# A change to a kernel

A Trainium2 kernel in raw Bass. Each change is traced through the code before it is run; then its result is given, and at the end why.

## The inputs

From the reference program:

~~~python
kernel_name = 'mk_vit_tower_cls_d1_tok_img256_3e24b0'
~~~

The reference program's inputs, by name, type and shape:

~~~text
x: float32 [32, 256, 64, 64]
cls_tok: float32 [1, 1, 256]
L0_tok_ln_q_w: float32 [256]
L0_tok_ln_q_b: float32 [256]
L0_tok_Wq: float32 [256, 256]
L0_tok_ln_kv_w: float32 [256]
L0_tok_ln_kv_b: float32 [256]
L0_tok_Wkv: float32 [512, 256]
L0_tok_proj_w: float32 [256, 256]
L0_tok_proj_b: float32 [256]
L0_attn_W_ih: float32 [256, 256]
L0_attn_W_hh: float32 [256, 256]
L0_attn_b_ih: float32 [256]
L0_attn_b_hh: float32 [256]
L0_ffn_router_w: float32 [8, 256]
L0_ffn_w1: float32 [8, 256, 256]
L0_ffn_b1: float32 [8, 256]
L0_ffn_w2: float32 [8, 256, 256]
L0_ffn_b2: float32 [8, 256]
~~~

## The kernel

This version passes the check below. Parts that the changes do not touch are left out, as marked.

~~~python
from contextlib import ExitStack
import concourse.bass as bass
from concourse import mybir
P = 128
F32 = mybir.dt.float32
F16 = mybir.dt.float16
ALU = mybir.AluOpType
ACT = mybir.ActivationFunctionType
X = mybir.AxisListType.X
B, C, IMG, STRIDE = 32, 256, 64, 4
HEADS, E = 8, 8
NPIX = STRIDE * STRIDE
D = C // HEADS
CC = C // P
TOKS = (IMG // STRIDE) ** 2
UNITS = B * TOKS // P
# ... lines 17 to 28 left out
T_ALL = UNITS + 1
SIZES = [31, 23, 11]
GROUPS = range(len(SIZES))
FIRST = [sum(SIZES[:g]) for g in GROUPS]
WIDE = 2 * P
TILES = [(2 * P * n + E * (WIDE - 1)) // WIDE for n in SIZES]
TILES_ALL = sum(TILES)
NT, NMAX = max(TILES), max(SIZES)
# ... lines 37 to 39 left out
class Turn:
    width = 1
    def __init__(self, j, k):
        self.j, self.k = j, k
        self.two = k % 2
    def count(self, per, plus):
        return self.j * (self.width * per) + (self.k * per + plus)
class Unit(Turn):
    width = XBUF
    def __init__(self, j, k):
        super().__init__(j, k)
        self.x = k % XBUF
        self.c = k % XC
    def before(self, n=1):
        return Unit(self.j, self.k - n)
def wait(eng, sem, unit, per, plus):
    v = unit.count(per, plus)
    if isinstance(v, int) and v <= 0:
        return
    eng.wait_ge(sem, v)
def wait_all(eng, waits):
    values = [(sem, unit.count(per, plus)) for sem, unit, per, plus in waits]
    for _, v in values:
        eng.compute_val(v)
    for sem, v in values:
# ... lines 65 to 76 stand in the diff
    first = FIRST[0] + SIZES[0] + 4 + 8
    return [t for t in (2 * (k - first), 2 * (k - first) + 1) if 0 <= t < SIZES[0]]
def vit_tower(nc, xc_in, xp_in, cls_tok, ln_q_w, ln_q_b, wqT, ln_kv_w, ln_kv_w_col, ln_kv_b, wk, wvT, projT, proj_b,
# ... lines 80 to 82 left out
    xs_dram = [nc.dram_tensor(f"xs{g}_dram", [TILES[g] * WIDE, C], F32, kind="Internal").ap() for g in GROUPS]
    ys_dram = [nc.dram_tensor(f"ys{g}_dram", [TILES[g] * WIDE, C], F32, kind="Internal").ap() for g in GROUPS]
    ctx = ExitStack()
    with ctx:
# ... lines 87 to 90 left out
        ident = sb("ident", [P, P])
# ... lines 92 to 102 left out
        rw_s = sb("rw_s", [P, CC, E])
        tokT = sb("tokT", [P, CC, P])
        tok = [sb(f"tok{i}", [P, C]) for i in range(2)]
# ... lines 106 to 115 left out
        lg_all = sb("lg_all", [P, T_ALL, E])
# ... lines 117 to 125 left out
        slot_u = [sb(f"slot{i}", [P, T_ALL], mybir.dt.uint32) for i in range(2)]
        etab = [sb(f"etab{g}", [P, TILES[g]], mybir.dt.int32) for g in GROUPS]
# ... lines 128 to 185 left out
        xnT = sa("xnT", [P, CC, P + 1])
        hT = [sa(f"hT{i}", [P, CC, P + 1]) for i in range(2)]
        zero = sa("zero", [P, C])
# ... lines 189 to 194 stand in the diff
            p_sum p_rec p_done pt_ps pd_done z_ps z_done zt_ps zT_done a_ps aT_done pj_ps h_done h_stat h_var h_ve_done h_rs_done
            xn_done nt_ps xnT_done h_ps hT_done ht_ps h2_done clsH_done
            zero_set cls_turned e_stat e_var e_ve e_rs tok_done base_done et_ps tokT_done lg_ps lg_done
            tri_done ones_set route le_done oh_done rk_ps rk_done slots_done tab etab_done w_hi w_lo""".split()
# ... lines 199 to 202 left out
        clear = [sem(f"rows{g}_clear") for g in GROUPS]
# ... lines 204 to 223 left out
        def unit_number(eng, u, ahead=0):
            n = u.j * XBUF + (u.k + ahead)
            return n if isinstance(n, int) else eng.snap(n, min_val=0, max_val=UNITS - 1)
        def wait_xc(eng, u):
            eng.wait_ge(xc_sem[u.c], XPARTS * 16 * (u.k // XC + 1))
        def wait_xp(eng, u):
            eng.wait_ge(xp_sem[u.x], XPARTS * (u.j * 16 + (u.k // XBUF + 1) * 16))
# ... lines 231 to 246 left out
        def route_norm(dve, t):
# ... lines 248 to 252 left out
            dve.tensor_scalar(tok[t % 2][:, :], h2[t % 2][:, :], emv[:, 0:1], ers[:, 0:1], ALU.subtract,
                              ALU.mult).then_inc(s["tok_done"], 1)
        def cls_out(dve, bank):
            dve.wait_ge(s["cls_turned"], 1)
            dve.wait_ge(base_out[0], 16 * UNITS // 2)
            dve.tensor_tensor(h2[0][0:B, :], bank[0:B, 0:C], cls_row[:, :], ALU.add).then_inc(s["h2_done"], 1)
        def route_scale(pool, t):
            pool.wait_ge(s["e_ve"], t + 1)
            pool.tensor_tensor(ers[:, :], eve[:, :], half_neg[:, 0:1], ALU.pow).then_inc(s["e_rs"], 1)
# ... lines 262 to 282 stand in the diff
            pe.wait_ge(s["h2_done"], UNITS)
# ... lines 284 to 296 stand in the diff
        def keep_row(sp, t):
            sp.wait_ge(s["tok_done"], t + 1)
            sp.dma_start(rows_dram[t], tok[t % 2][:, :]).then_inc(row_out[t % 2], 16)
        x_in = xp_sem + xc_sem + [sem(f"x{i}_in") for i in range(XT - XBUF - XC)]
        x_before = [XPARTS * 16 * len(range(i, UNITS, XBUF)) for i in range(XBUF)]
        x_before += [XPARTS * 16 * len(range(i, UNITS, XC)) for i in range(XC)] + [0] * (XT - XBUF - XC)
# ... lines 303 to 305 left out
        def row_ready(eng, t):
            for p in range(2):
                eng.wait_ge(row_out[p], 16 * len(range(p, FIRST[group_of(t)] + SIZES[group_of(t)], 2)))
        def load_row(sp, t, xrow=xrow, xrow_in=xrow_in, sent=sent, first=0):
# ... lines 310 to 314 left out
        def scatter(pool, t, xrow=xrow, xrow_in=xrow_in, sent=sent, first=0):
            g = group_of(t)
            i, q = (t - first) % len(xrow), (t - first) // len(xrow)
            n = B if t == UNITS else P
            pool.wait_ge(s["slots_done"], g + 1)
            pool.wait_ge(clear[g], 16 * ((2 * TILES[g] + 2) // 3))
            pool.wait_ge(xrow_in[i], 16 * (q + 1))
            for k in range(2):
                pool.indirect_dma_start(xs_dram[g], bass.IndirectOffsetOnAxis(ap=slot_u[k][0:n, t:t + 1], axis=0),
                                        xrow[i][0:n, :], None).then_inc(sent[i], 16)
        def chain_views(g):
            n = SIZES[g]
# ... lines 327 to 331 left out
        def route_exp(act, g):
            n, S, T = chain_views(g)
            act.wait_ge(s["route"], ROUTE * g + 2)
            act.activation(S["le"], S["ls"], ACT.Exp).then_inc(s["le_done"], 1)
        def route_ranks(pe, g, bank):
            n = SIZES[g]
            o = bank[:, 256:256 + (n + 1) * E]
            ahead = lambda i: oh16[:, i, :].unsqueeze(1).to_broadcast([P, n - i, E])
            pe.wait_ge(s["oh_done"], g + 1)
            pe.matmul(o[:, 0:E], tri16[:, :], oh16[:, 0, :], start=True, stop=True)
            pe.matmul(o[:, E:(n + 1) * E], ones16[:, :], ahead(0), start=True, stop=False)
            pe.matmul(o[:, E:n * E], tri16[:, :], oh16[:, 1:n, :].rearrange("p n e -> p (n e)"), start=False, stop=False)
            for i in range(1, n):
                last = pe.matmul(o[:, (i + 1) * E:(n + 1) * E], ones16[:, :], ahead(i), start=False, stop=(i == n - 1))
            last.then_inc(s["rk_ps"], 1)
        def ranks_out(act, g, bank):
            n = (SIZES[g] + 1) * E
            act.wait_ge(s["rk_ps"], g + 1)
            act.activation(ranks_s[:, 0:n], bank[:, 256:256 + n], ACT.Copy).then_inc(s["rk_done"], 1)
        def route_piece(dve, g, part):
            n, S, T = chain_views(g)
            a, b = FIRST[g], FIRST[g] + n
            over = lambda v: v.unsqueeze(2).to_broadcast([P, n, E])
            io = iota8[:, :].unsqueeze(1).to_broadcast([P, n, E])
            done = [ROUTE * g + PARTS[part]]
# ... lines 357 to 367 left out
            if part == 0:
                dve.wait_ge(s["lg_done"], b)
                lg = lg_all[:, a:b, :]
# ... lines 371 to 393 left out
            if part == 5:
                dve.wait_ge(s["rk_done"], g + 1)
# ... lines 396 to 402 left out
            if part == 6:
# ... lines 404 to 410 left out
            assert done[0] == ROUTE * g + PARTS[part + 1], (part, done[0] - ROUTE * g)
            if part == 7:
# ... lines 413 to 429 left out
        def _(sp):
            row_of = lambda a, n: a.partition_broadcast(n)
            loads = [(ident[:, :], ident_in), (spread[:, :], spread_in), (fold[:, :], fold_in),
# ... lines 433 to 444 left out
                     (rw_s[:, :, :], routerT.rearrange("(c p) e -> p c e", p=P)),
# ... lines 446 to 459 left out
            pieces = [(g, q, min(q + 3, 2 * TILES[g])) for g in GROUPS for q in range(0, 2 * TILES[g], 3)]
            sp.wait_ge(s["zero_set"], 1)
            def clear_rows(sp, n):
# ... lines 463 to 469 stand in the diff
                for q in scatter_now(u.k):
                    load_row(sp, q)
                if mid and v.k + XC < UNITS:
                    wait(sp, s["s_ps"], v, 1, 1)
                    load_xc(sp, v.c, v.k + XC)
                if u.k == UNITS - 1:
                    sp.wait_ge(s["s_ps"], UNITS - 2)
                    for e in range(E):
                        sp.dma_start(w1_in_s[:, e, :, :], w1[e].rearrange("(c p) n -> p c n", p=P)).then_inc(w1_in, 16)
                if u.k == UNITS:
# ... lines 480 to 485 stand in the diff
                if u.k == UNITS + 2:
                    sp.wait_ge(s["s_ps"], UNITS)
                    for q in range(RX):
# ... lines 489 to 497 stand in the diff
            pool.memset(zero[:, :], 0.0).then_inc(s["zero_set"], 1)
            pool.memset(ones16[:, :], 1.0).then_inc(s["ones_set"], 1)
            pool.memset(avg, 1.0 / C).then_inc(s["mem_set"], 1)
# ... lines 501 to 508 left out
            def mean_scale(pool, u):
                wait(pool, s["q_ve_done"], u, 1, 1)
                pool.tensor_tensor(q_rs[:, :], q_ve[:, :], half_neg[:, 0:1], ALU.pow).then_inc(s["q_rs_done"], 1)
            def mean_base(pool, u):
                wait(pool, s["rT_done"], u, 1, 1)
                if isinstance(u.j, int) and u.j * XBUF + u.k == 0:
                    pool.wait_ge(s["w_ready"], 2)
                wait(pool, s["h_done"], u, 1, -3)
                pool.tensor_tensor(rc[u.x][:, :], rT[:, :], cvec[:, :], ALU.add).then_inc(s["rc_done"], 1)
            def pixel_scale(pool, u):
# ... lines 519 to 527 left out
                pool.tensor_tensor(rs_own[u.two][:, :, :], rs_px[:, :].unsqueeze(2).to_broadcast([P, G, TS]),
                                   own[:, :].unsqueeze(1).to_broadcast([P, G, TS]), ALU.mult).then_inc(s["own_done"], 1)
            def token_scale(pool, w):
                wait(pool, s["h_ve_done"], w, 1, 1)
                pool.tensor_tensor(h_rs[:, :], h_ve[:, :], half_neg[:, 0:1], ALU.pow).then_inc(s["h_rs_done"], 1)
            def keep_cls(pool, z):
# ... lines 534 to 555 stand in the diff
        def _(act):
            act.wait_ge(s["consts_in"], 16 * (NCONST + 1))
            act.wait_ge(s["mem_set"], 6)
# ... lines 559 to 561 left out
            act.activation(vb_col, FB[:, 0:CC], ACT.Copy).then_inc(s["prep_act"], 1)
            act.activation(qb_col[:, :], FB[:, 8:8 + CC], ACT.Copy).then_inc(s["prep_act"], 1)
            act.wait_ge(s["cls_pe"], 1)
            act.activation(xnT[:, :, P:P + 1], SB[:, 0:CC * B].rearrange("p (c b) -> p c b", b=B)[:, :, 0:1],
                           ACT.Copy).then_inc(s["w_ready"], 1)
            def mean_out(act, u):
                wait(act, s["rT_ps"], u, 1, 1)
                wait(act, s["rc_done"], u, 1, 0)
                wait(act, s["rn_done"], u, 1, 0)
                act.activation(rT[:, :], FB[:, 0:C], ACT.Copy).then_inc(s["rT_done"], 1)
            def rn_out(act, u):
                wait(act, s["rn_ps"], u, 1, 1)
                act.activation(rnT[:, :, :].rearrange("p c t -> p (c t)"), FB[:, 0:C], ACT.Copy).then_inc(s["rnT_done"], 1)
            def q_out(act, u):
                wait(act, s["q_ps"], u, 1, 1)
                for m in range(CC):
                    act.activation(qT[:, m, :], FB[:, m * P:(m + 1) * P], ACT.Identity, bias=qb_col[:, m:m + 1]).then_inc(s["qT_done"], 1)
            def u_out(act, u):
                wait(act, s["u_ps"], u, 1, 1)
                wait(act, s["s_ps"], u, 1, -1)
                uv = u_s[u.two][:, :, :, :, :].rearrange("p c g (m k) t -> p k m (c g) t", k=4)
                for k in range(4):
                    act.activation(uv[:, k, :, :, :], BIG[k][:, :].rearrange("p (m a t) -> p m a t", m=CC, t=TS),
                                   ACT.Copy).then_inc(s["u_done"], 1)
            def rep_out(act, u):
                wait(act, s["rep_ps"], u, 1, 1)
                wait(act, s["sc_done"], u, 1, 0)
                act.activation(rs_rep[:, :], SB[:, 0:P], ACT.Copy).then_inc(s["rep_done"], 1)
# ... lines 590 to 592 left out
            def z_out(act, v, fills):
                for f in fills:
                    r, half = f % 2, f // 2
                    wait(act, s["z_ps"], v, 2, half + 1)
                    act.activation(z_s[:, r, 2 * half:2 * half + 2, :].rearrange("p a c -> p (a c)"), BIG[2 * r + half][:, :],
                                   ACT.Copy).then_inc(s["z_done"], 1)
            def zT_out(act, w, f):
                r, c = f // 2, f % 2
                wait(act, s["zt_ps"], w, 4, f + 1)
                act.activation(zT[:, c, :, :].rearrange("p h (a r t) -> p r h a t", r=2, t=TS)[:, r, :, :, :],
                               BIG[f][:, :].rearrange("p (a h t) -> p h a t", h=HEADS, t=TS), ACT.Copy).then_inc(s["zT_done"], 1)
            def a_out(act, w):
                wait(act, s["a_ps"], w, 1, 1)
                act.activation(aT[:, :, :].rearrange("p c t -> p (c t)"), AB[:, 0:C], ACT.Copy, scale=C ** 0.5).then_inc(s["aT_done"], 1)
            def xn_out(act, z):
                wait(act, s["nt_ps"], z, 1, 1)
                wait(act, s["h_ps"], z, 1, 0)
                act.activation(xnT[:, :, 0:P], RB[:, 0:C].rearrange("p (c t) -> p c t", t=P), ACT.Copy).then_inc(s["xnT_done"], 1)
            def hidden(act, z):
                wait(act, s["h_ps"], z, 1, 1)
                n = P + 1 if z.two == 0 else P
                if z.two == 0:
                    b = z.j * HALVES + z.k // HALVES
                    if not (isinstance(b, int) and b == 0):
                        act.wait_ge(s["clsH_done"], b)
                for m in range(CC):
                    act.activation(hT[z.two][:, m, 0:n], RB[:, m * 256:m * 256 + n], ACT.Tanh,
                                   bias=rnn_b[:, m:m + 1]).then_inc(s["hT_done"], 1)
            def weights_high(act, k):
                if k == 0:
                    act.wait_ge(s["z_ps"], 2 * (UNITS - 3))
                    act.wait_ge(w1_in, 16 * E)
                if k == 2:
                    act.wait_ge(s["z_ps"], 2 * (UNITS - 2))
                    act.wait_ge(w2_in, 16 * E)
# ... lines 628 to 673 stand in the diff
        @block.tensor
        def _(pe):
            mm = pe.matmul
            pe.wait_ge(s["consts_in"], 16 * (NCONST + 1))
            pe.wait_ge(s["mem_set"], 6)
            for m in range(CC):
                for c in range(CC):
                    last = mm(FB[:, m:m + 1], raw_v[:, c, m * P:(m + 1) * P], lkv_b[:, c:c + 1],
                              start=(c == 0), stop=(c == CC - 1))
            last.then_inc(s["prep_pe"], 1)
            for m in range(CC):
                for c in range(CC):
                    last = mm(FB[:, 8 + m:9 + m], raw_q[:, c, m * P:(m + 1) * P], lq_b[:, c:c + 1],
# ... lines 687 to 689 left out
            for c in range(CC):
                last = mm(AB[:, 0:C], avg, sv[:, c, :], start=(c == 0), stop=(c == CC - 1))
            last.then_inc(s["prep_pe"], 1)
            pe.wait_ge(s["prep_dve"], 6)
            for c in range(CC):
                last = mm(RB[:, 0:C], vb_rep[:, c, :], pj_s[:, c, :], start=(c == 0), stop=(c == CC - 1))
            last.then_inc(s["prep_pe"], 1)
            pe.wait_ge(s["cls_dve"], 4)
            for c in range(CC):
                last = pe.transpose(SB[:, c * B:(c + 1) * B], cxn[:, c * P:(c + 1) * P], ident[0:B, 0:B])
            last.then_inc(s["cls_pe"], 1)
            pe.wait_ge(s["w_ready"], 2)
            pe.wait_ge(s["tri_done"], 1)
            pe.wait_ge(s["ones_set"], 1)
# ... lines 704 to 713 stand in the diff
                                  start=(q == 0), stop=(q == 3))
                last.then_inc(s["rT_ps"], 1)
            def turn_rn(pe, u):
                wait(pe, s["rn_done"], u, 1, 1)
                for c in range(CC):
                    last = pe.transpose(FB[:, c * P:(c + 1) * P], rn[:, c * P:(c + 1) * P], ident[:, :])
                last.then_inc(s["rn_ps"], 1)
            def queries(pe, u):
                wait(pe, s["rnT_done"], u, 1, 1)
                for m in range(CC):
                    for c in range(CC):
                        last = mm(FB[:, m * P:(m + 1) * P], wq_s[:, c, m * P:(m + 1) * P], rnT[:, c, :],
                                  start=(c == 0), stop=(c == CC - 1))
                last.then_inc(s["q_ps"], 1)
            def project(pe, u, back):
                wait(pe, s["qT_done"], u, 2, 2)
                if back:
# ... lines 731 to 737 left out
            def turn_rs(pe, u):
                wait(pe, s["wide_done"], u, 1, 1)
                wait(pe, s["pd_done"], u, 1, 0)
                pe.transpose(SB[:, 0:P], rs_wide[:, :, :].rearrange("p g h -> p (g h)"), ident[:, :]).then_inc(s["rep_ps"], 1)
            def score(pe, u, half):
# ... lines 743 to 746 left out
                for n in (2 * half, 2 * half + 1):
                    for r in range(2):
                        for c in range(CC):
                            for k in range(4):
                                g = 2 * (4 * n + k) + r
                                last = mm(SB[32 * k:32 * k + 32, (2 * n + r) * SUB:(2 * n + r + 1) * SUB],
                                          u_s[u.two][:, c, g, :, :].rearrange("p h t -> p (h t)"),
# ... lines 754 to 756 left out
            def fold_patches(pe, v):
                wait(pe, s["s_masked"], v, 1, 1)
                for n in range(4):
                    last = mm(SB[32 * n:32 * n + 32, 0:P], pick[:, :], sm[:, 2 * n:2 * n + 2, :].rearrange("p r n -> p (r n)"),
                              start=True, stop=True)
                last.then_inc(s["c_ps"], 1)
            def turn_p(pe, v):
                wait(pe, s["p_done"], v, 1, 1)
                pe.transpose(SB[:, 0:P], pr[:, :, :].rearrange("p t n -> p (t n)"), ident[:, :]).then_inc(s["pt_ps"], 1)
            def weigh(pe, v, front, half):
                if half == 0:
                    wait(pe, s["pd_done"], v, 1, 1)
                    if front:
# ... lines 770 to 780 left out
            def turn_z(pe, w, f):
                r, c = f // 2, f % 2
                wait(pe, s["z_done"], w, 4, 3 + r)
                for n in range(4):
                    last = pe.transpose(BIG[f][:, n * P:(n + 1) * P], z_s[:, r, n, c * P:(c + 1) * P], ident[:, :])
                last.then_inc(s["zt_ps"], 1)
            def values(pe, w):
                wait(pe, s["zT_done"], w, 4, 4)
                wait(pe, s["h_done"], w, 1, 0)
                for hh in range(2):
                    for c in range(CC):
                        for k in range(4):
                            h = 4 * hh + k
                            last = mm(AB[32 * k:32 * k + 32, hh * P:(hh + 1) * P], wv_s[:, c, h * D:(h + 1) * D], zT[:, c, h, :],
                                      start=(c == 0), stop=(c == CC - 1))
                last.then_inc(s["a_ps"], 1)
            def project_out(pe, w):
                wait(pe, s["aT_done"], w, 1, 1)
                for c in range(CC):
                    last = mm(AB[:, 0:C], aT[:, c, :], pj_s[:, c, :], start=(c == 0), stop=(c == CC - 1))
                last.then_inc(s["pj_ps"], 1)
            def turn_xn(pe, z):
                wait(pe, s["xn_done"], z, 1, 1)
                wait(pe, s["h2_done"], z, 1, 0)
                for c in range(CC):
                    last = pe.transpose(RB[:, c * P:(c + 1) * P], xn[:, c * P:(c + 1) * P], ident[:, :])
                last.then_inc(s["nt_ps"], 1)
            def recur(pe, z, m):
                n = P + 1 if z.two == 0 else P
                o = RB[:, m * 256:m * 256 + n]
                if m == 0:
                    wait(pe, s["xnT_done"], z, 1, 1)
                for c in range(CC):
                    mm(o, hh_s[:, c, m * P:(m + 1) * P], hT[z.two][:, c, 0:n], start=(c == 0), stop=False)
                for c in range(CC):
                    last = mm(o, ih_s[:, c, m * P:(m + 1) * P], xnT[:, c, 0:n], start=False, stop=(c == CC - 1))
                if m == CC - 1:
                    last.then_inc(s["h_ps"], 1)
            def turn_h(pe, z):
                wait(pe, s["hT_done"], z, 2, 2)
# ... lines 821 to 875 stand in the diff
            n = [0]
            def chain(ins):
                n[0] += 1
# ... lines 879 to 892 left out
            for c in range(CC):
                chain(dve.tensor_scalar(vb_rep[:, c, :], ident[:, :], 0.0, vb_col[:, c:c + 1], ALU.mult, ALU.add))
# ... lines 895 to 899 left out
            for c in range(CC):
                chain(dve.tensor_tensor(wv_s[:, c, :], sv[:, c, :], AB[:, 0:C], ALU.subtract))
            dve.tensor_copy(tri16[:, :], tri32).then_inc(s["tri_done"], 1)
            dve.tensor_tensor(cvec[:, :], RB[:, 0:C], projb_row, ALU.add).then_inc(s["w_ready"], 1)
            def stats(dve, u, pairs):
                for j in pairs:
                    if j == 0:
                        wait_xp(dve, u)
                        wait(dve, s["px_ve_done"], u, 1, 0)
                    dve.bn_stats(st[:, j, :], xp[u.x][:, 2 * j:2 * j + 2, :].rearrange("p i c -> p c i")).then_inc(s["st_done"], 1)
# ... lines 910 to 913 left out
            def mean_stats(dve, u):
                wait(dve, s["rn_done"], u, 1, 0)
                wait(dve, s["rT_done"], u, 1, 1)
                dve.bn_stats(qst[:, :], rT[:, :]).then_inc(s["q_stat"], 1)
                wait(dve, s["q_stat"], u, 1, 1)
                dve.memset(held[:, :], 0.0)
                dve.bn_aggr(qmv[:, :], qst[:, :]).then_inc(s["q_var"], 1)
                wait(dve, s["q_var"], u, 1, 1)
                dve.tensor_scalar(q_ve[:, :], qmv[:, 1:2], EPS, None, ALU.add).then_inc(s["q_ve_done"], 1)
            def mean_norm(dve, u):
                wait(dve, s["q_rs_done"], u, 1, 1)
                wait(dve, s["rn_ps"], u, 1, 0)
                dve.tensor_scalar(rn[:, :], rT[:, :], qmv[:, 0:1], q_rs[:, 0:1], ALU.subtract, ALU.mult).then_inc(s["rn_done"], 1)
            def unmask(dve, v):
                wait(dve, s["s_ps"], v, 1, 1)
                dve.tensor_tensor(sm[:, :, :], SB[:, :].rearrange("p (a n) -> p a n", n=SUB),
                                  fold[:, :].unsqueeze(1).to_broadcast([P, SUBS // 4, SUB]), ALU.mult).then_inc(s["s_masked"], 1)
            def logits_in(dve, v):
                wait(dve, s["c_ps"], v, 1, 1)
                wait(dve, s["rep_done"], v, 1, 1)
                dve.tensor_tensor(sc[:, :, :].rearrange("p t n -> p (t n)"), SB[:, 0:P], rs_rep[:, :], ALU.mult).then_inc(s["sc_done"], 1)
                wait(dve, s["sc_done"], v, 1, 1)
                dve.tensor_reduce(mx[:, :], sc[:, :, :], X, ALU.max).then_inc(s["c_max"], 1)
                wait(dve, s["c_max"], v, 1, 1)
                dve.tensor_tensor(sc[:, :, :], sc[:, :, :], mx[:, :].unsqueeze(2).to_broadcast([P, GP, NPIX]),
                                  ALU.subtract).then_inc(s["c_sub"], 1)
            def total(dve, v):
                wait(dve, s["ex_done"], v, 1, 1)
                dve.tensor_reduce(den[:, :], ex[:, :, :], X, ALU.add).then_inc(s["p_sum"], 1)
            def divide(dve, v):
                wait(dve, s["p_sum"], v, 1, 1)
                dve.reciprocal(rden[:, :], den[:, :]).then_inc(s["p_rec"], 1)
                wait(dve, s["p_rec"], v, 1, 1)
                dve.tensor_tensor(pr[:, :, :], ex[:, :, :], rden[:, :].unsqueeze(2).to_broadcast([P, GP, NPIX]),
                                  ALU.mult).then_inc(s["p_done"], 1)
            def spread_p(dve, v):
# ... lines 950 to 952 left out
                dve.tensor_tensor(pd[:, :, :, :],
                                  SB[:, 0:P].rearrange("p (g h) -> p g h", h=HEADS).unsqueeze(3).to_broadcast([P, G, HEADS, TS]),
                                  rs_own[v.two][:, :, :].unsqueeze(2).to_broadcast([P, G, HEADS, TS]), ALU.mult).then_inc(s["pd_done"], 1)
            def token_stats(dve, w):
# ... lines 957 to 959 left out
                dve.tensor_tensor(h_s[w.two][:, :], AB[:, 0:C], rc[w.x][:, :], ALU.add).then_inc(s["h_done"], 1)
                wait(dve, s["h_done"], w, 1, 1)
                dve.bn_stats(hst[:, :], h_s[w.two][:, :]).then_inc(s["h_stat"], 1)
# ... lines 963 to 968 left out
            def token_norm(dve, z):
                wait(dve, s["h_rs_done"], z, 1, 1)
                wait(dve, s["nt_ps"], z, 1, 0)
                dve.tensor_scalar(xn[:, :], h_s[z.two][:, :], hmv[:, 0:1], h_rs[:, 0:1], ALU.subtract,
                                  ALU.mult).then_inc(s["xn_done"], 1)
            def token_out(dve, z):
                wait(dve, s["ht_ps"], z, 1, 1)
                if z.k >= 2:
                    dve.wait_ge(base_out[z.two], 16 * (z.k // 2))
                dve.tensor_tensor(h2[z.two][:, :], RB[:, 0:C], h_s[z.two][:, :], ALU.add).then_inc(s["h2_done"], 1)
            def weights_low(dve, k):
                src, hi, lo = (w1_in_s, w1h, w1l) if k < 2 else (w2_in_s, w2h, w2l)
                for e in range(k % 2 * 4, k % 2 * 4 + 4):
# ... lines 982 to 1020 stand in the diff
                    weights_low(dve, k)
            over_slots(dve, slot)
# ... lines 1023 to 1025 left out
        BEFORE = [sum(TILES[:g]) for g in GROUPS]
# ... lines 1027 to 1037 left out
        mid = [sb(f"mid{i}", [P, C]) for i in range(2)]
        fin = [sb(f"fin{i}", [P, C]) for i in range(RF)]
        TT, L1, Y, RK = pbank[0:2], pbank[2:5], pbank[5:7], pbank[7]
# ... lines 1041 to 1047 left out
        ga_before = [32 * len(range(q, SIZES[0], RX)) for q in range(RX)] + [0] * (RF - RX)
        hb_in = [sem(f"e_hb{i}_in") for i in range(RF)]
        out_done = clear + xrow_in + [w1_in, w2_in, s["consts_in"]]
        out_before = [16 * ((2 * TILES[g] + 2) // 3) for g in GROUPS]
        out_before += [16 * len(range(q, SIZES[0], RX)) for q in range(RX)] + [16 * E, 16 * E, 16 * (NCONST + 1)]
        def tile_of(k):
            g = [g for g in GROUPS if BEFORE[g] <= k][-1]
            return g, k - BEFORE[g]
        def rows_of(t):
            return B if t == UNITS else P
# ... lines 1058 to 1065 left out
        rest = range(SIZES[0], T_ALL)
# ... lines 1067 to 1071 left out
        def _(sp):
            def load_x(sp, k):
                g, j = tile_of(k)
                if j == 0 and g > 0:
                    for q in range(RX2):
                        sp.wait_ge(sent2[q], 32 * len(range(q, FIRST[g] + SIZES[g] - SIZES[0], RX2)))
# ... lines 1078 to 1095 left out
            for k in range(N + 1):
# ... lines 1097 to 1100 left out
                if k in (3, 5):
                    keep_row(sp, UNITS - 1 + (k - 3) // 2)
                    keep_base(sp, UNITS - 1 + (k - 3) // 2)
# ... lines 1104 to 1118 left out
        def _(pool):
            def gather(pool, t):
                g = group_of(t)
                n, q = rows_of(t), t % RF
                if t == FIRST[g]:
# ... lines 1124 to 1130 left out
            for t in (UNITS - 1, UNITS):
                route_scale(pool, t)
                route_base(pool, t)
            ring = (xrow2, xrow2_in, sent2, SIZES[0])
            for t in rest[:RX2 - 1]:
                load_row(pool, t, *ring)
            for t in rest:
                scatter(pool, t, *ring)
# ... lines 1139 to 1143 left out
        def _(act):
            def turned(act, k):
# ... lines 1146 to 1148 left out
                act.activation(xT[k % 3][:, 0, :, :], TT[k % 2][:, :].rearrange("p (c n) -> p c n", c=CC),
                               ACT.Copy).then_inc(s["xT_done"], 1)
# ... lines 1151 to 1165 left out
            for k in range(-4, N):
                if k + 4 < N:
                    turned(act, k + 4)
# ... lines 1169 to 1177 stand in the diff
                    ranks_out(act, len(SIZES) - 1, RK)
        @block2.tensor
        def _(pe):
            mm = pe.matmul
            def turn_x(pe, k):
# ... lines 1183 to 1185 left out
                for q in range(CC):
                    for i in range(2):
                        last = pe.transpose(TT[k % 2][:, (2 * q + i) * P:(2 * q + i + 1) * P],
                                            xt[k % XT][:, i, q * P:(q + 1) * P], ident[:, :])
# ... lines 1190 to 1225 left out
            for k in range(-4, N):
                if k + 4 < N:
                    turn_x(pe, k + 4)
                if 0 <= k + 2 < N:
                    first(pe, k + 2, chosen[k + 2])
# ... lines 1231 to 1239 stand in the diff
                    second(pe, k, chosen.pop(k))
                if 0 <= k + 3 < N:
                    chosen[k + 3] = expert(pe, k + 3)
        @block2.vector
        def _(dve):
# ... lines 1245 to 1265 left out
            def final(dve, t):
# ... lines 1267 to 1269 left out
                dve.scalar_tensor_tensor(mid[t % 2][0:n, :], y1[q][0:n, :], gate[0][0:n, t:t + 1], hb[q][0:n, :], ALU.mult,
# ... lines 1271 to 1274 left out
                dve.scalar_tensor_tensor(fin[q][0:n, :], y2[q][0:n, :], gate[1][0:n, t:t + 1], mid[t % 2][0:n, :], ALU.mult,
                                         ALU.add).then_inc(s["f_done"], 1)
            for k in range(-4, N + 1):
# ... lines 1278 to 1283 left out
                if k in (0, 2):
                    route_stats(dve, UNITS - 1 + k // 2)
                if k in (1, 3):
                    route_norm(dve, UNITS - 1 + k // 2)
                if k == 1:
                    cls_out(dve, RK)
                if piece_at(k) is not None:
                    route_piece(dve, len(SIZES) - 1, piece_at(k))
# ... lines 1292 to 1296 left out
def kernel(x, cls_tok, L0_tok_ln_q_w, L0_tok_ln_q_b, L0_tok_Wq, L0_tok_ln_kv_w, L0_tok_ln_kv_b, L0_tok_Wkv,
# ... lines 1298 to 1305 left out
    xg = xg.reshape(B, HALVES, h // HALVES, P, C // P, h, NPIX).transpose(0, 1, 3, 4, 2, 5, 6).reshape(UNITS, P, C // P, PIX)
    xpix = xg.reshape(UNITS, P, C // P, G, P).transpose(0, 4, 3, 2, 1).reshape(UNITS, P, G, C)
# ... lines 1308 to 1337 left out
~~~

## The check

Each version is built for the chip and then run in the instruction-level simulator with its race detector on. The run must end, and the outputs must be finite and agree with the reference within bounds. A version can fail by a data race, a semaphore race, a deadlock, NaN or inf, wrong values, a read of memory that it has not written, or a refusal by the build. The simulator fills memory that was never written with NaN and refuses most reads of bytes that still belong to an earlier tile. The race detector takes semaphore waits and drains, with what follows from them, as order. Queue order serves between TensorE's matmuls and transposes, except in the row-tile case below; on another engine it does not order a compute instruction's write after an earlier compute instruction's read, whatever the distance. It also counts as data races, when nothing orders them, two engines on one PSUM bank and 32-partition quadrant, reads included; two matmuls from different row tiles of one tiling mode into one bank and quadrant; and two Pool instructions in which different Q7 cores both read or both write the same 16 partitions, the cores being counted from each operand's start partition. A wait on an engine's compute instruction covers its earlier compute instructions. Most reads of SBUF or PSUM bytes last written under another tensor's name are refused, padding included.

## Change 1, to the kernel above

~~~diff
--- before.py
+++ after.py
@@ -65,12 +65,14 @@
         if not isinstance(v, int) or v > 0:
             eng.wait_ge(sem, v)
 def over_slots(eng, slot):
-    for k in range(UNITS + 3):
-        slot(eng, Unit(0, k), k < UNITS, 0 < k <= UNITS, 1 < k <= UNITS + 1, 2 < k <= UNITS + 2, k > 3)
+    for k in range(-1, UNITS + 3):
+        slot(eng, Unit(0, k), k < UNITS - 1, 0 <= k < UNITS, 0 < k <= UNITS, 1 < k <= UNITS + 1, 2 < k <= UNITS + 2, k > 3)
 def group_of(t):
     return [g for g in GROUPS if FIRST[g] <= t][-1]
 def pieces_now(k):
     return [(g, k - FIRST[g] - SIZES[g] - 4) for g in GROUPS[:-1] if 0 <= k - FIRST[g] - SIZES[g] - 4 < 8]
+def ranked_before(k):
+    return sum(FIRST[g] + SIZES[g] + 4 + 4 < k for g in GROUPS[:-1])
 def weights_now(k):
     return {UNITS - 1: [0], UNITS: [1], UNITS + 1: [2, 3]}.get(k, [])
 def scatter_now(k):
@@ -189,6 +191,7 @@
         xrow = [sa(f"xrow{i}", [P, C]) for i in range(RX)]
         pbank = [ctx.enter_context(nc.psum_tensor(f"bank{i}", [P, 512], F32)) for i in range(8)]
         FB, SB, AB, RB, BIG = pbank[0], pbank[1], pbank[2], pbank[3], pbank[4:8]
+        turned_tok, tok_logits = FB[:, C:2 * C], AB[:, C:C + E]
         names = """consts_in mem_set prep_pe prep_act prep_dve cls_pe cls_dve cls_pool w_ready
             rT_ps rT_done q_stat q_var q_ve_done q_rs_done rn_done rc_done rn_ps rnT_done q_ps qT_done u_ps u_done
             st_done px_ve_done px_done wide_done own_done rep_ps rep_done s_ps s_masked c_ps sc_done c_max c_sub ex_done
@@ -262,21 +265,21 @@
         def route_base(pool, t):
             pool.wait_ge(s["tok_done"], t + 1)
             pool.tensor_tensor(h2[t % 2][:, :], h2[t % 2][:, :], tok[t % 2][:, :], ALU.add).then_inc(s["base_done"], 1)
-        def turn_tok(pe, t, bank):
+        def turn_tok(pe, t, turned):
             pe.wait_ge(s["tok_done"], t + 1)
             if t == UNITS - 1:
                 pe.wait_ge(s["h2_done"], T_ALL)
             if t >= UNITS - 1:
                 pe.wait_ge(s["lg_done"], t)
-            if t + 4 < UNITS:
-                pe.wait_ge(s["qT_done"], 2 * (t + 5))
             for c in range(CC):
-                last = pe.transpose(bank[:, c * P:(c + 1) * P], tok[t % 2][:, c * P:(c + 1) * P], ident[:, :])
+                last = pe.transpose(turned[:, c * P:(c + 1) * P], tok[t % 2][:, c * P:(c + 1) * P], ident[:, :])
             last.then_inc(s["et_ps"], 1)
-        def logits(pe, t, bank):
+        def logits(pe, t, lg):
             pe.wait_ge(s["tokT_done"], t + 1)
+            if t > 0:
+                pe.wait_ge(s["lg_done"], t)
             for c in range(CC):
-                last = pe.matmul(bank[:, 256:256 + E], tokT[:, c, :], rw_s[:, c, :], start=(c == 0), stop=(c == CC - 1))
+                last = pe.matmul(lg, tokT[:, c, :], rw_s[:, c, :], start=(c == 0), stop=(c == CC - 1))
             last.then_inc(s["lg_ps"], 1)
         def turn_cls(pe, bank):
             pe.wait_ge(s["clsH_done"], B)
@@ -284,13 +287,13 @@
             for c in range(CC):
                 last = pe.transpose(bank[0:B, c * P:(c + 1) * P], clsH[:, c, :], ident[:, :])
             last.then_inc(s["cls_turned"], 1)
-        def route_turned(act, t, bank):
+        def route_turned(act, t, turned):
             act.wait_ge(s["et_ps"], t + 1)
             act.wait_ge(s["lg_ps"], t)
-            act.activation(tokT[:, :, :].rearrange("p c t -> p (c t)"), bank[:, 0:C], ACT.Copy).then_inc(s["tokT_done"], 1)
-        def route_logits(act, t, bank):
+            act.activation(tokT[:, :, :].rearrange("p c t -> p (c t)"), turned, ACT.Copy).then_inc(s["tokT_done"], 1)
+        def route_logits(act, t, lg):
             act.wait_ge(s["lg_ps"], t + 1)
-            act.activation(lg_all[:, t, :], bank[:, 256:256 + E], ACT.Copy).then_inc(s["lg_done"], 1)
+            act.activation(lg_all[:, t, :], lg, ACT.Copy).then_inc(s["lg_done"], 1)
         def keep_base(sp, t):
             sp.wait_ge(s["base_done"], t + 1)
             sp.dma_start(base_dram[t], h2[t % 2][:, :]).then_inc(base_out[t % 2], 16)
@@ -463,7 +466,7 @@
                 g, q, e = pieces[n]
                 sp.dma_start(xs_dram[g][q * P:e * P, :].rearrange("(k p) r -> p k r", p=P),
                              zero[:, :].unsqueeze(1).to_broadcast([P, e - q, C])).then_inc(clear[g], 16)
-            def slot(sp, u, front, mid, back, end, late):
+            def slot(sp, u, ahead, front, mid, back, end, late):
                 v, t = u.before(), u.k - 4
                 if mid and 0 <= u.k - 2 < len(pieces):
                     clear_rows(sp, u.k - 2)
@@ -480,6 +483,9 @@
                     sp.wait_ge(s["s_ps"], UNITS - 1)
                     for e in range(E):
                         sp.dma_start(w2_in_s[:, e, :, :], w2[e].rearrange("(c p) n -> p c n", p=P)).then_inc(w2_in, 16)
+                if late:
+                    keep_row(sp, t)
+                    keep_base(sp, t)
                 if mid and v.k + XBUF < UNITS:
                     wait(sp, s["z_ps"], v, 2, 2)
                     load_xp(sp, v.x, v.k + XBUF)
@@ -489,9 +495,6 @@
                         sp.wait_ge(sent[q], 32 * len(range(q, SIZES[0], RX)))
                     for k in range(AHEAD):
                         load_tile(sp, 0, k, k)
-                if late:
-                    keep_base(sp, t)
-                    keep_row(sp, t)
             over_slots(sp, slot)
         @block.gpsimd
         def _(pool):
@@ -534,22 +537,24 @@
                 wait(pool, s["hT_done"], z, 2, 2)
                 b = z.j * HALVES + z.k // HALVES
                 pool.tensor_copy(clsH[:, :, bass.ds(b, 1)], hT[0][:, :, P:P + 1]).then_inc(s["clsH_done"], 1)
-            def slot(pool, u, front, mid, back, end, late):
-                w, z = u.before(2), u.before(3)
-                if front:
-                    mean_scale(pool, u)
-                    mean_base(pool, u)
+            def slot(pool, u, ahead, front, mid, back, end, late):
+                n, w, z = u.before(-1), u.before(2), u.before(3)
+                rows = scatter_now(u.k)
                 if late:
                     route_scale(pool, u.k - 4)
+                    route_base(pool, u.k - 4)
+                if end and z.two == 0:
+                    keep_cls(pool, z)
+                for t in rows[:1]:
+                    scatter(pool, t)
                 if front:
                     pixel_scale(pool, u)
                 if back:
                     token_scale(pool, w)
-                if end and z.two == 0:
-                    keep_cls(pool, z)
-                if late:
-                    route_base(pool, u.k - 4)
-                for t in scatter_now(u.k):
+                if ahead:
+                    mean_base(pool, n)
+                    mean_scale(pool, n)
+                for t in rows[1:]:
                     scatter(pool, t)
             over_slots(pool, slot)
         @block.scalar
@@ -628,46 +633,40 @@
                 src, dst = (w1_in_s, w1h) if k < 2 else (w2_in_s, w2h)
                 for e in range(k % 2 * 4, k % 2 * 4 + 4):
                     act.activation(dst[:, e, :, :], src[:, e, :, :], ACT.Copy, scale=WSC).then_inc(s["w_hi"], 1)
-            def slot(act, u, front, mid, back, end, late):
-                v, w, z = u.before(), u.before(2), u.before(3)
-                if front:
-                    mean_out(act, u)
+            def slot(act, u, ahead, front, mid, back, end, late):
+                n, v, w, z = u.before(-1), u.before(), u.before(2), u.before(3)
+                if end:
+                    xn_out(act, z)
+                for g, part in pieces_now(u.k):
+                    if part == 1:
+                        route_exp(act, g)
+                    if part == 5:
+                        ranks_out(act, g, FB)
                 if back:
-                    zT_out(act, w, 0)
-                if back:
-                    zT_out(act, w, 1)
+                    for f in range(4):
+                        zT_out(act, w, f)
                 if front:
                     rn_out(act, u)
+                if end:
+                    hidden(act, z)
+                if front:
+                    q_out(act, u)
                 if back:
-                    zT_out(act, w, 2)
-                    zT_out(act, w, 3)
+                    a_out(act, w)
                 if mid:
                     exps(act, v)
                 if front:
-                    q_out(act, u)
-                if end:
-                    xn_out(act, z)
-                if back:
-                    a_out(act, w)
-                if front:
                     u_out(act, u)
                 if late:
-                    route_turned(act, u.k - 4, FB)
-                if end:
-                    hidden(act, z)
-                if late:
-                    route_logits(act, u.k - 4, FB)
-                if mid:
-                    z_out(act, v, [0, 1])
-                for g, part in pieces_now(u.k):
-                    if part == 0:
-                        route_exp(act, g)
-                    if part == 4:
-                        ranks_out(act, g, FB)
+                    route_turned(act, u.k - 4, turned_tok)
+                if ahead:
+                    mean_out(act, n)
                 if front:
                     rep_out(act, u)
                 if mid:
-                    z_out(act, v, [2, 3])
+                    z_out(act, v, range(4))
+                if late:
+                    route_logits(act, u.k - 4, tok_logits)
                 for k in weights_now(u.k):
                     weights_high(act, k)
             over_slots(act, slot)
@@ -704,10 +703,6 @@
             def means(pe, u):
                 wait_xp(pe, u)
                 wait(pe, s["qT_done"], u, 2, 0)
-                wait(pe, s["lg_done"], u, 1, -4)
-                ranked = sum(FIRST[g] + SIZES[g] + 4 + 4 < u.k for g in GROUPS[:-1])
-                if ranked:
-                    pe.wait_ge(s["rk_done"], ranked)
                 for q in range(4):
                     for k in range(4):
                         last = mm(FB[32 * k:32 * k + 32, 0:C], spread[:, 24 - 8 * q:56 - 8 * q], xp[u.x][:, 4 * k + q, :],
@@ -821,55 +816,52 @@
                 for c in range(CC):
                     last = pe.transpose(RB[:, c * P:(c + 1) * P], hT[z.two][:, c, 0:P], ident[:, :])
                 last.then_inc(s["ht_ps"], 1)
-            def slot(pe, u, front, mid, back, end, late):
-                v, w, z = u.before(), u.before(2), u.before(3)
-                if front:
-                    means(pe, u)
+            def slot(pe, u, ahead, front, mid, back, end, late):
+                n, v, w, z = u.before(-1), u.before(), u.before(2), u.before(3)
                 if mid:
                     score(pe, v, 0)
+                if end:
+                    turn_xn(pe, z)
                 if back:
-                    turn_z(pe, w, 0)
-                    turn_z(pe, w, 1)
+                    for f in range(4):
+                        turn_z(pe, w, f)
+                if front:
+                    turn_rn(pe, u)
+                if end:
+                    recur(pe, z, 0)
+                    recur(pe, z, 1)
                 if mid:
                     score(pe, v, 1)
-                if back:
-                    turn_z(pe, w, 2)
                 if front:
-                    turn_rn(pe, u)
-                if back:
-                    turn_z(pe, w, 3)
+                    queries(pe, u)
                 if mid:
                     fold_patches(pe, v)
-                if end:
-                    turn_xn(pe, z)
-                if front:
-                    queries(pe, u)
                 if back:
                     values(pe, w)
                 if front:
                     project(pe, u, back)
+                if back:
+                    project_out(pe, w)
                 if mid:
                     turn_p(pe, v)
-                if late:
-                    turn_tok(pe, u.k - 4, FB)
-                if end:
-                    recur(pe, z, 0)
-                    recur(pe, z, 1)
-                if back:
-                    project_out(pe, w)
                 if end:
                     turn_h(pe, z)
                 if late:
-                    logits(pe, u.k - 4, FB)
-                for g, part in pieces_now(u.k):
-                    if part == 4:
-                        pe.wait_ge(s["lg_done"], u.k - 3)
-                        route_ranks(pe, g, FB)
+                    if ranked_before(u.k):
+                        pe.wait_ge(s["rk_done"], ranked_before(u.k))
+                    turn_tok(pe, u.k - 4, turned_tok)
+                if ahead:
+                    means(pe, n)
+                if front:
+                    turn_rs(pe, u)
                 if mid:
                     weigh(pe, v, front, 0)
                     weigh(pe, v, front, 1)
-                if front:
-                    turn_rs(pe, u)
+                if late:
+                    logits(pe, u.k - 4, tok_logits)
+                for g, part in pieces_now(u.k):
+                    if part == 4:
+                        route_ranks(pe, g, FB)
             over_slots(pe, slot)
         @block.vector
         def _(dve):
@@ -982,39 +974,38 @@
                     dve.wait_ge(s["w_hi"], 4 * k + e % 4 + 1)
                     dve.scalar_tensor_tensor(lo[:, e, :, :], src[:, e, :, :], WSC, hi[:, e, :, :], ALU.mult,
                                              ALU.subtract).then_inc(s["w_lo"], 1)
-            def slot(dve, u, front, mid, back, end, late):
-                v, w, z = u.before(), u.before(2), u.before(3)
+            def slot(dve, u, ahead, front, mid, back, end, late):
+                n, v, w, z = u.before(-1), u.before(), u.before(2), u.before(3)
                 if front:
-                    stats(dve, u, [0, 1, 2])
-                    mean_stats(dve, u)
-                    stats(dve, u, [3, 4])
-                    mean_norm(dve, u)
+                    stats(dve, u, range(5))
                 if late:
                     route_stats(dve, u.k - 4)
-                if mid:
-                    unmask(dve, v)
-                if end:
-                    token_norm(dve, z)
+                if front:
+                    stats(dve, u, [5])
                 if late:
                     route_norm(dve, u.k - 4)
                 if front:
-                    stats(dve, u, [5])
-                if mid:
-                    logits_in(dve, v)
-                if front:
                     stats(dve, u, [6])
                 if mid:
-                    total(dve, v)
-                    divide(dve, v)
+                    unmask(dve, v)
                 if front:
                     stats(dve, u, [7])
                     pixel_var(dve, u)
                 if mid:
+                    logits_in(dve, v)
+                    total(dve, v)
+                    divide(dve, v)
                     spread_p(dve, v)
                 if back:
                     token_stats(dve, w)
                 if end:
                     token_out(dve, z)
+                if ahead:
+                    mean_stats(dve, n)
+                if back:
+                    token_norm(dve, w)
+                if ahead:
+                    mean_norm(dve, n)
                 for g, part in pieces_now(u.k):
                     route_piece(dve, g, part)
                 for k in weights_now(u.k):
@@ -1169,9 +1160,9 @@
                 if 0 <= k + 2 < N:
                     gelus(act, k + 2)
                 if k in (2, 4):
-                    route_turned(act, UNITS - 2 + k // 2, RK)
+                    route_turned(act, UNITS - 2 + k // 2, RK[:, 0:C])
                 if k in (3, 5):
-                    route_logits(act, UNITS - 2 + k // 2, RK)
+                    route_logits(act, UNITS - 2 + k // 2, RK[:, 256:256 + E])
                 if piece_at(k) == 0:
                     route_exp(act, len(SIZES) - 1)
                 if piece_at(k) == 4:
@@ -1231,9 +1222,9 @@
                 if k == 0:
                     turn_cls(pe, RK)
                 if k in (2, 4):
-                    turn_tok(pe, UNITS - 2 + k // 2, RK)
+                    turn_tok(pe, UNITS - 2 + k // 2, RK[:, 0:C])
                 if k in (3, 5):
-                    logits(pe, UNITS - 2 + k // 2, RK)
+                    logits(pe, UNITS - 2 + k // 2, RK[:, 256:256 + E])
                 if piece_at(k) == 4:
                     route_ranks(pe, len(SIZES) - 1, RK)
                 if k >= 0:
~~~

### Trace

1. Hunks in order.
- `over_slots`: starts at k=-1 and adds `ahead` (k<63). `front` becomes 0<=k<64.
- `ranked_before(k)`: helper, true count 1 for k>39 and 2 for k>62.
- New views: `turned_tok` = FB[:,256:512], `tok_logits` = AB[:,256:264].
- `turn_tok`: loses the `qT_done` wait and writes a view. `logits` gains an `lg_done>=t` wait. `route_turned` and `route_logits` read the views.
- SP slot: `keep_row` and `keep_base` move before `load_xp`.
- Pool slot: reordered, `mean_*` run for unit n=k+1.
- ACT slot: reordered. `route_exp` moves to part 1 and `ranks_out` to part 5, both at the head of the slot.
- `means`: loses the `lg_done` and `rk_done` waits.
- PE slot: reordered. `route_ranks` goes to the slot end without its `lg_done` wait, and `turn_tok` gains an `rk_done` wait.
- DVE slot: reordered, `token_norm(w)` under `back`.
- Block 2: the same RK regions, passed as views.

2. Orders in slot k (UNITS=64; n=k+1, v=k-1, w=k-2, z=k-3, t=k-4).
PE: score0(v), turn_xn(z), turn_z(w), turn_rn(k), recur(z), score1(v), queries(k), fold(v), values(w), project(k), project_out(w), turn_p(v), turn_h(z), turn_tok(t), means(n), turn_rs(k), weigh(v), logits(t), route_ranks.
ACT: xn_out, route_exp/ranks_out, zT_out, rn_out, hidden, q_out, a_out, exps, u_out, route_turned, mean_out, rep_out, z_out, route_logits, weights_high.

3. Bank FB (bank 0), `turn_tok` write. The Trainium skill, "PSUM — Partial Sum Buffer", states that two engines on one bank and quadrant collide even on disjoint columns. So every FB access has to be ordered, whatever its columns.
Does `turn_tok(t)` still follow `q_out(k)` after losing its `qT_done` wait? `project(pe,u)` earlier in the slot has `wait(pe, s["qT_done"], u, 2, 2)`, which is 2k+2 and covers both reads of `q_out(k)`. For k>=64 the wait from slot 63 covers the last ones. Closed.

4. Bank FB, `means(n)` against `route_turned(t)`. First late slot k=4, t=0, n=5.
- `turn_tok(0)` writes FB[:,256:512] and raises `et_ps` to 1.
- PE goes straight on to `means(5)`. Its waits are `wait_xp` and `wait(pe, s["qT_done"], u, 2, 0)` = 10. It writes `FB[32*k:32*k+32, 0:C]` for k=0..3, so all four quadrants.
- ACT runs `route_turned(0)` with waits `et_ps>=1` and `lg_ps>=0`, then reads FB[:,256:512] on all 128 partitions. It has no wait on `rT_ps`, because the first such wait is in `mean_out(n)`, which comes after it.

Does anything put `route_turned(0)` before `means(5)`? `qT_done`=10 comes from `q_out(4)`, which stands before `route_turned` in the ACT slot, so it does not cover that read. `wait_xp(5)` depends on `load_xp`, issued by SP after `z_ps` of unit 5-XBUF. That is PE's `weigh` in slot 6-XBUF, which is slot 4 or earlier for XBUF>=2. `weigh` in slot 4 follows `means(5)`, so XBUF=2 would cycle. With XBUF>=3 it is an earlier slot, and its waits reach only earlier ACT work.
SP's moved `keep_row` and `keep_base` wait on `tok_done` and `base_done`, from DVE and Pool, not on `tokT_done`. The only PE wait on `tokT_done>=1` is in `logits(0)`, after `means(5)`.

Does anything put `means(5)` before `route_turned(0)`? The ACT instructions ahead of it in slot 4 wait on `nt_ps`, `zt_ps`, `rn_ps`, `h_ps`, `q_ps`, `a_ps`, `u_ps` and `s_ps`, all raised before `turn_tok` in PE order. The waits of `exps` are left out; `exps` feeds `turn_p`, so they also precede `turn_tok`. `et_ps` is raised by `turn_tok`, which stands before `means` in PE order.
The removed `wait(pe, s["lg_done"], u, 1, -4)` used to place the means after both route reads. Now a TensorE write and a ScalarE read share bank 0, every quadrant, with no order either way. This is a bank conflict in every slot k=4..62.

5. Can a deadlock arrive first? Slot -1: `means(0)` waits for xp and skips `qT_done` 0. `mean_out(0)` needs `rT_ps`=1. `mean_stats(0)` raises `q_ve_done`. Pool runs `mean_base(0)` (`rT_done`, `w_ready>=2`, both raised in the prologues), then `mean_scale(0)`, and `mean_norm(0)` gives `rn_done`=1.
`mean_base(n)` waits `h_done>=n-3`: token_stats(k-3), which ran in slot k-1. Met.
Slot k: `turn_rn(k)` needs `rn_done`=k+1 from slot k-1. `turn_xn(k-3)` needs `xn_done`=k-2 from `token_norm` in DVE slot k-1. `token_norm(w)` needs `nt_ps>=k-2` from `turn_xn(k-3)` at the head of PE slot k, and `h_rs_done` from Pool, which waits on `token_stats(w)` just before it.
DVE `spread_p(v)` precedes `token_stats(w)`; its waits are left out. `turn_rs(k)` waits `pd_done>=k` from `spread_p(k-1)`, which follows `turn_p`. `mean_stats(n)` waits `mean_out(n)`, which follows `means(n)`, and `means(n)` needs nothing later from DVE.
The waits of `project` when `back`, of `weigh`, `route_stats` and `route_norm` are left out. On the printed lines no cycle appears through slot 4.

6. SB: `score0(v)` in slot k writes SB after `rep_out(k-1)` and `spread_p(k-2)` read it. Its waits (lines 743 to 746) are left out. In the earlier order `turn_rs` and `rep_out` also ended the slot before the scores, so those lines decide it and nothing is claimed. `turn_p(v)` waits `p_done`, which follows `logits_in`'s read of SB on DVE. Closed.

7. AB, `tok_logits`. `logits(t)` writes AB after `token_stats(w)` reads AB[:,0:C] on DVE. `weigh` waits `pd_done` from `spread_p(v)`, which precedes `token_stats`, so that wait does not cover it. `logits` waits `tokT_done` and `lg_done` only. ACT's `route_turned` has no chain to `h_done` of w. `turn_rs` waits `wide_done`, from `pixel_scale(k)`, ahead of `token_scale(w)`. So `logits(0)` and `token_stats(2)` look unordered on bank 2 as well, later in slot 4, unless the hidden waits in `weigh` cover it.
Next, `values(w+1)` against `route_logits(t)`: it waits `zT_done` from the next ACT slot, which covers the earlier ACT read. That one closes.

8. `route_ranks` in slot 39 writes FB[:,256:512]. It follows `logits(35)`, whose `tokT_done` wait covers `route_turned`. Against `mean_out(40)`, which comes after `route_turned` on ACT, only `weigh`'s hidden waits could give order. `ranks_out` in slot 40 reads FB while `turn_rn(40)` writes it. `turn_z` waits `z_done` from slot 39, before `ranks_out`, and `turn_rn` waits only `rn_done`. That is another probable conflict, much later.

9. Legality and first reads: both views are fp32 PSUM inside one bank, written by PE before ACT reads them. No new SBUF is allocated. Block 2 addresses are unchanged, so the build has nothing new to refuse.

10. Weighing. Step 4 is certain on the printed lines: the PE write of `means(5)` and the ACT read of `route_turned(0)` meet on bank FB with no semaphore path in either direction, at slot 4. Steps 7 and 8 are later or depend on unseen lines, and step 5 shows no deadlock before it. The forecast is a data race, reported as a PSUM bank conflict on FB.

Verdict before the run: it fails with a data race (chance of passing: 4 in 100).

### Result

The version failed with a data race.

~~~text
PsumBankConflict: PSUM bank conflict (core 0): Activation READ(bank0) and the earlier PE WRITE(bank0) both use PSUM bank 0, partitions 0-31, and nothing orders them: the earlier instruction is PE instruction #717 and engine Activation is only synchronized with PE instructions through #708.
Prior Instruction I-6808 :  PE Matmult out=[dt.float32@bank0_set:[[512, 32], [1, 256]]] in=[dt.float32@xp1_set+512:[[4096, 128], [1, 256]], dt.float32@spread_set+8:[[56, 128], [1, 32]]] start_tensor_calc=False stop_tensor_calc=False tile_size=(128, 32) tile_position=(0, 0) 
Current Instruction I-2965 : ACT Activation wait:S[lg_ps]>=0 out=[dt.float32@tokT_set:[[256, 128], [1, 256]]] in=[dt.float32@bank0_set+256:[[512, 128], [1, 256]], 0, 1, 0] func=ActivationFunctionType.Copy  update:S[tokT_done]++1
~~~

## Trying a fix

Step 4 found this fault: PE #717 is a `means` matmul from `xp1_set`, while Activation's `route_turned` is synchronized only through #708. `means` must wait for that read. Steps 7 and 8 name the same slip at `logits`, `route_ranks` and `turn_rn`; those orders are supplied too.

~~~diff
--- before.py
+++ after.py
@@ -704,4 +704,5 @@
                 wait_xp(pe, u)
                 wait(pe, s["qT_done"], u, 2, 0)
+                wait(pe, s["tokT_done"], u, 1, -4)
                 for q in range(4):
                     for k in range(4):
@@ -827,4 +828,6 @@
                         turn_z(pe, w, f)
                 if front:
+                    if ranked_before(u.k):
+                        pe.wait_ge(s["rk_done"], ranked_before(u.k))
                     turn_rn(pe, u)
                 if end:
@@ -848,6 +851,4 @@
                     turn_h(pe, z)
                 if late:
-                    if ranked_before(u.k):
-                        pe.wait_ge(s["rk_done"], ranked_before(u.k))
                     turn_tok(pe, u.k - 4, turned_tok)
                 if ahead:
@@ -859,7 +860,9 @@
                     weigh(pe, v, front, 1)
                 if late:
+                    pe.wait_ge(s["h_done"], min(u.k - 1, UNITS))
                     logits(pe, u.k - 4, tok_logits)
                 for g, part in pieces_now(u.k):
                     if part == 4:
+                        wait(pe, s["rT_done"], n, 1, 1)
                         route_ranks(pe, g, FB)
             over_slots(pe, slot)
~~~

`means(5)` now waits for `tokT_done` 1, and each later one for the token read of its own slot. `logits` follows the DVE read of AB, `route_ranks` follows `mean_out`, and `turn_rn` follows `ranks_out`. Each awaited instruction needs only PE work issued before the wait, so no cycle shows on the printed lines. The risk lies in left-out waits of `score`, `pixel_scale` and `token_stats`, whose neighbours were reordered; they likely still hold. Chance of passing: 72 in 100.

The patched version passed the check.

The run confirms that the five edits pass together; it tested none alone, and the patched version was not run on a chip. The `tokT_done` wait cures the reported conflict. It holds `means` behind `route_turned`, which stands behind `exps` and `u_out` on ScalarE; the two use bank FB in the same quadrants, so they were never allowed to overlap. The other order, not run, would put `means` before `turn_tok` and let `turn_tok` wait for `rT_done`, with `mean_out` also moved before `route_turned`. The remark on left-out waits was a guess.

## Why change 1 failed

The rule, applied by the message and stated in the Trainium skill, "PSUM — Partial Sum Buffer": two engines on one bank and quadrant need an order, even on disjoint columns. That page reports error 1004 and wrong reads when the accesses overlap, so on a chip this read could deliver wrong values to `tokT` (not run). Before the change, `wait(pe, s["lg_done"], u, 1, -4)` held `means` behind both route reads.

The trace in hindsight. Step 4 decided it. One clause of step 5 is false as written: `rT_done` is not raised in a prologue but by `mean_out(0)` in slot -1; only the two increments of `w_ready` come from the prologues. The conclusion of that step is unaffected. The result settles that no deadlock came before slot 4, where step 5 lacked several waits. Step 4 assumed the waits of `exps` and left the value of `XBUF` open, so step 10 was too strong in calling it certain on the printed lines; step 6 rested on left-out lines; step 7 guessed the source of `wide_done`.

The conflicts suspected in steps 7 and 8 were not reached, so no run shows that they would have been reported; for `logits` and for `route_ranks` against `mean_out`, it also depends on the left-out waits of `weigh`. The patched version orders each by a printed wait: `h_done` before `logits`, `rT_done` before `route_ranks`, and `rk_done` before `turn_rn`.

To carry over. When a schedule is reordered or a wait removed around a shared PSUM bank, list every TensorE write and every ScalarE or VectorE access per bank and quadrant, and find a semaphore path, direct or through other engines, for each pair on different engines. Disjoint columns of one bank give no protection.
